# A change to a kernel

A Trainium2 kernel in raw Bass. Each change is traced through the code before it is run; then its result is given, and at the end why.

## The inputs

The reference program's inputs, by name, type and shape:

~~~text
x: float32 [128, 64, 512]
cond_2048: float32 [128, 512]
L0_cond_coupling: float32 [512, 512]
L0_cond_bias: float32 [512]
L1_cond_W_emb: float32 [512, 1024]
L1_cond_b_emb: float32 [1024]
L1_cond_g_norm: float32 [512]
L1_cond_W_qkv: float32 [512, 1536]
L1_cond_g_q: float32 [32]
L1_cond_g_k: float32 [32]
L1_cond_W_out: float32 [512, 512]
~~~

## The kernel

This version passes the check below. Parts that the changes do not touch are left out, as marked.

~~~python
from contextlib import ExitStack
import numpy as np
import concourse.bass as bass
from concourse import mybir
F32 = mybir.dt.float32
F32R = mybir.dt.float32r
I32 = mybir.dt.int32
ALU = mybir.AluOpType
ACT = mybir.ActivationFunctionType
AX = mybir.AxisListType
P = 128
DT, EPSILON, ALPHA, BETA, CLAMP = 0.01, 0.08, 0.7, 0.8, 20.0
HEADS, EPS = 16, 1e-6
STAGES = 4
P_SHIFT = ALPHA / BETA
def rk4_weights():
    q1, q2, q3, q4, p, drive = np.eye(6)
    half = 0.5 * DT
    def dp(q, p_stage):
        return EPSILON * (q - BETA * p_stage)
    p2 = p + half * dp(q1, p)
    p3 = p + half * dp(q2, p2)
# ... lines 23 to 30 left out
    step = [half, half, DT, DT / 6.0]
    return step, [[float(v) for v in b] for b in base], [float(v) for v in p_next]
def fhn_attention_kernel(nc, x, cond, coupling, bias, w_emb, b_emb, g_norm, w_qkv, g_q, g_k, w_out, out):
    B, T, N = x.shape
    C = N // P
    D = N // HEADS
    HG = P // D
    G = HEADS // HG
    HP = HEADS // 2
    PAIRS = B * T // P
    assert B == P and 2 * T == P and C * P == N and G == C
    A_STEP, BASE, P_NEXT = rk4_weights()
    Q1, Q2, Q3, Q4, PP, DR = range(6)
    NEWTON_STEPS = 3
    ROOT_OPS = 4 + 3 * NEWTON_STEPS
    COMBOS = 11
    x1_scratch = nc.dram_tensor("x1_scratch", (B, T, N), F32, kind="Internal").ap()
    qk_scratch = nc.dram_tensor("qk_scratch", (B, T, 2 * N), F32, kind="Internal").ap()
    v_scratch = nc.dram_tensor("v_scratch", (B, 2, T, N), F32, kind="Internal").ap()
    with ExitStack() as ctx:
        def sb(name, shape, dt=F32):
            return ctx.enter_context(nc.sbuf_tensor(name, shape, dt))
        def sem(name):
            return ctx.enter_context(nc.semaphore(name))
        psum = ctx.enter_context(nc.psum_tensor("psum", [P, 8, 512], F32))
# ... lines 56 to 64 left out
        emb_bias = sb("emb_bias", [P, 2 * N])
        gq_col = sb("gq_col", [P, 1])
        gk_col = sb("gk_col", [P, 1])
        gqk_col = sb("gqk_col", [P, 1])
        condT = sb("condT", [P, C, P])
        stage_w = sb("stage_w", [P, C, 3 * N])
# ... lines 71 to 78 left out
        p_state = sb("p_state", [P, N])
# ... lines 80 to 115 left out
        qk_norm = qk_row
        KT_diag = staged[:, 8 * N:12 * N].rearrange("p (g b h k) -> p g b h k", g=G, b=2, h=HG)
        PT = base_all[:, 0:2 * N].rearrange("p (h n) -> p h n", h=HP)
        shifted = base_all[:, 2 * N:4 * N].rearrange("p (h k) -> p h k", h=HEADS)
# ... lines 120 to 122 left out
        QT = sb("QT", [P, G, P])
# ... lines 124 to 127 left out
        o_row, y_copy, oT_hi, oT_lo = xn, xg, xnT_hi, xnT_lo
        cond_in, couple_in, wqkv_in, wout_in, wemb_in, rows_in, gcols_in = (
            sem(n) for n in ("cond_in", "couple_in", "wqkv_in", "wout_in", "wemb_in", "rows_in", "gcols_in"))
        ident_zero, ident_ready, zeros_ready = sem("ident_zero"), sem("ident_ready"), sem("zeros_ready")
        coupT_ready, coup_hi_ready, coup_split = sem("coupT_ready"), sem("coup_hi_ready"), sem("coup_split")
        condT_done, condT_copied = sem("condT_done"), sem("condT_copied")
        emb_done, emb_read, emb_step = sem("emb_done"), sem("emb_read"), sem("emb_step")
        wqkv_hi_ready, wqkv_split = sem("wqkv_hi_ready"), sem("wqkv_split")
        wout_hi_ready, wout_split = sem("wout_hi_ready"), sem("wout_split")
        bias_ready, gqk_ready, gqk_step = sem("bias_ready"), sem("gqk_ready"), sem("gqk_step")
        q_ready, qT_ready, tanh_hi_ready, tanh_ready, tanh_lo_ready, coupled = (
            sem(n) for n in ("q_ready", "qT_ready", "tanh_hi_ready", "tanh_ready", "tanh_lo_ready", "coupled"))
        sq_ready, cube_ready, b_ready, combos = sem("sq_ready"), sem("cube_ready"), sem("b_ready"), sem("combos")
        drive_ready, drive_s_ready, p_s_ready, q1_s_ready = (
            sem(n) for n in ("drive_ready", "drive_s_ready", "p_s_ready", "q1_s_ready"))
# ... lines 143 to 162 left out
        def rows(t):
            return bass.ds(t, 1)
        block = ctx.enter_context(nc.Block())
        @block.sync
        def _(sp):
# ... lines 168 to 176 left out
            for k in range(2):
                sp.dma_start(wemb_nat[1 + k], wemb_rows[:, 2 * k:2 * k + 2, N:2 * N]).then_inc(wemb_in, 16)
            for h in range(HG):
                sp.dma_start(gq_col[h * D:(h + 1) * D, :], g_q.unsqueeze(1)).then_inc(gcols_in, 16)
                sp.dma_start(gk_col[h * D:(h + 1) * D, :], g_k.unsqueeze(1)).then_inc(gcols_in, 16)
            sp.wait_ge(coupT_ready, C)
            sp.dma_start(wqkv_nat, w_qkv.rearrange("(c p) n -> p c n", c=C)).then_inc(wqkv_in, 16)
            sp.wait_ge(emb_done, 1)
            sp.dma_start(wout_f32[:, :, :], w_out.rearrange("(c p) n -> p c n", c=C)).then_inc(wout_in, 16)
            def load_x(t, k):
                sp.wait_ge(x1_ready, t - 1)
                sp.dma_start(x_in[k][:, :], x[:, rows(t), :].rearrange("b o n -> b (o n)")).then_inc(x_loaded[k], 16)
            def store_x1(t):
                sp.wait_ge(x1_ready, t + 1)
                sp.dma_start(x1_scratch[:, rows(t), :].rearrange("b o n -> b (o n)"), x1[:, :]).then_inc(x1_stored, 16)
            def store_qk(t):
                sp.wait_ge(qk_copied, t + 1)
                sp.dma_start(qk_scratch[:, rows(t), :].rearrange("b o n -> b (o n)"), qk_row[:, :]).then_inc(qk_stored, 16)
            def store_v(t):
                sp.wait_ge(v_ready, t + 1)
                sp.dma_start(v_scratch[:, :, rows(t), :].rearrange("b e o n -> b e (o n)"), v_row[:, :, :]).then_inc(v_stored, 16)
            def step(t, k, ahead=True):
                if ahead:
                    load_x(t + 1, 1 - k)
                store_x1(t - 1)
                store_qk(t - 2)
                store_v(t - 2)
# ... lines 204 to 218 left out
            def tile_of(a, i):
                return a[bass.ds(i, 1)]
            def load_qk(i, k):
                sp.dma_start(qk_in[k], tile_of(qk_tok, i).rearrange("o p n -> (o p) n")).then_inc(qk_loaded[k], 16)
            def load_vx(i, k):
                sp.dma_start(v_in[k], tile_of(v_tok, i).rearrange("o p b n -> (o p) b n")).then_inc(v_loaded[k], 16)
                sp.dma_start(x1_in[k][:, :], tile_of(x1_tok, i).rearrange("o p n -> (o p) n")).then_inc(x1_loaded[k], 16)
            def store_y(i, k):
                sp.wait_ge(y_ready, i + 1)
                sp.dma_start(tile_of(y_tok, i).rearrange("o p n -> (o p) n"), y_row[k]).then_inc(y_stored[k], 16)
            def refill_qk(i, k):
                sp.wait_ge(qkn_ready, i - 1)
                load_qk(i, k)
# ... lines 232 to 239 left out
            def steady(i, k, qk=True, first=False, store=True):
                if qk:
                    refill_qk(i + 4, k)
                if not first:
                    sp.wait_ge(O_ready, i)
                    sp.wait_ge(resid_ready, i)
                load_vx(i + 1, 1 - k)
                if store:
                    store_y(i - 2, k)
# ... lines 249 to 260 left out
        def _(pe):
            def couple(n):
                for c in range(C):
                    if c == 0:
                        pe.wait_ge(tanh_hi_ready, n + 1)
                    pe.matmul(ps_couple, tanh_hi[:, c * P:(c + 1) * P], couple_hi[:, c, :], start=(c == 0), stop=False)
                for c in range(C):
                    pe.matmul(ps_couple, tanh_hi[:, c * P:(c + 1) * P], couple_lo[:, c, :], start=False, stop=False)
                for c in range(C):
                    if c == 0:
                        pe.wait_ge(tanh_lo_ready, n + 1)
                    mm = pe.matmul(ps_couple, tanh_lo[:, c * P:(c + 1) * P], couple_hi[:, c, :], start=False, stop=(c == C - 1))
                mm.then_inc(coupled, 1)
            def transpose_q(src, ready, count):
                pe.wait_ge(ready, count)
                for c in range(C):
                    mm = pe.transpose(ps_qT[:, c * P:(c + 1) * P], src[:, c * P:(c + 1) * P], ident[:, :])
                mm.then_inc(qT_ready, 1)
            PRODUCTS = [(a, w, c) for a, w in ((xnT_hi, wqkv_hi), (xnT_hi, wqkv_lo), (xnT_lo, wqkv_hi)) for c in range(C)]
# ... lines 280 to 297 left out
            def transpose_xn(t):
                pe.wait_ge(xn_ready, t + 1)
                for c in range(C):
                    mm = pe.transpose(ps_xnT[:, c * P:(c + 1) * P], xn[:, c * P:(c + 1) * P], ident[:, :])
                mm.then_inc(xnT_ready, 1)
# ... lines 303 to 311 left out
            mm.then_inc(condT_done, 1)
            pe.wait_ge(coup_split, C)
            transpose_q(q[0], q_ready, 1)
            def embed(j):
                half, c = divmod(j, C)
                if j == 0:
                    pe.wait_ge(wemb_in, 48)
                    pe.wait_ge(condT_copied, 1)
                w = wemb_nat[0][:, c, :] if half == 0 else wemb_nat[1 + c // 2][:, c % 2, :]
                mm = pe.matmul(psum[:, 5 + half, :], condT[:, c, :], w,
                               start=(c == 0), stop=(c == C - 1))
                if c == C - 1:
                    mm.then_inc(emb_done, 1)
            BEFORE, AFTER = (5, 5, 5, 5), (5, 2, 5, 4)
            FIRST = (BEFORE[2] + AFTER[2] + BEFORE[3] + AFTER[3], 36 - BEFORE[1] - AFTER[1], 0, BEFORE[2] + AFTER[2])
            assert FIRST[0] + BEFORE[0] + AFTER[0] == FIRST[1]
            def step(t, ahead, fill_two, fill_one, fill_embed=False):
                n = t * STAGES
                for s in range(STAGES):
                    couple(n + s)
                    lo, mid, hi = FIRST[s], FIRST[s] + BEFORE[s], FIRST[s] + BEFORE[s] + AFTER[s]
                    fill = fill_two if s < 2 else fill_one
                    of = t - 2 if s < 2 else t - 1
                    if fill:
                        project(of, lo, mid)
                    if fill_embed:
                        embed(2 * s)
                    if s < STAGES - 1:
                        transpose_q(q[s + 1], q_ready, n + s + 2)
                    elif ahead:
                        transpose_q(qraw, combos, COMBOS * (t + 1) + 1)
                    if fill:
                        project(of, mid, hi)
                    if fill_embed:
                        embed(2 * s + 1)
                    if s == 1 and fill_one:
                        transpose_xn(t - 1)
            assert 2 * STAGES == 2 * C
            step(0, True, False, False, fill_embed=True)
            step(1, True, False, True)
            step(2, True, True, True)
            step(3, True, True, True)
            with pe.Fori(2, T // 2 - 1) as m:
                for k in range(2):
                    step(m * 2 + k, True, True, True)
            step(T - 2, True, True, True)
            step(T - 1, False, True, True)
            project(T - 2, FIRST[0], 36)
            transpose_xn(T - 1)
            project(T - 1, 0, 36)
            def transpose_qk(i):
                pe.wait_ge(qkn_ready, i + 1)
                for g in range(G):
                    pe.transpose(ps_QT[:, g * P:(g + 1) * P], qk_norm[:, g * P:(g + 1) * P], ident[:, :])
                for g in range(G):
                    mm = pe.transpose(ps_KT[:, g * P:(g + 1) * P], qk_norm[:, N + g * P:N + (g + 1) * P], ident[:, :])
                mm.then_inc(QKT_ready, 1)
            def scores(i):
                pe.wait_ge(QT_copied, i + 1)
                pe.wait_ge(KT_copied, i + 1)
                for g in range(G):
                    for b in range(2):
                        mm = pe.matmul(ps_S[b * T:(b + 1) * T, g * HG * T:(g + 1) * HG * T],
                                       QT[:, g, b * T:(b + 1) * T],
                                       KT_diag[:, g, b, :, :].rearrange("p h k -> p (h k)"), start=True, stop=True)
                    if g % (G // 2) == G // 2 - 1:
                        mm.then_inc(S_ready, 1)
            def transpose_probs(i):
                pe.wait_ge(probs_ready, 2 * i + 2)
                for hp in range(HP):
                    mm = pe.transpose(ps_PT[:, hp * P:(hp + 1) * P],
                                      probs[:, 2 * hp:2 * hp + 2, :].rearrange("p h k -> p (h k)"), ident[:, :])
                mm.then_inc(PT_ready, 1)
            def attend(i, k, m, first):
                if not first:
                    pe.wait_ge(oT_lo_ready, i)
                pe.wait_ge(PT_copied, i + 1)
                pe.wait_ge(v_loaded[k], 16 * m + 16)
                for hp in range(HP):
                    for b in range(2):
                        mm = pe.matmul(ps_O[b * T:(b + 1) * T, hp * 2 * D:(hp + 1) * 2 * D],
                                       PT[:, hp, b * T:(b + 1) * T], v_in[k][:, b, hp * 2 * D:(hp + 1) * 2 * D],
                                       start=True, stop=True)
                mm.then_inc(O_ready, 1)
            def transpose_o(i):
                pe.wait_ge(o_ready, i + 1)
                for c in range(C):
                    mm = pe.transpose(ps_O[:, c * P:(c + 1) * P], o_row[:, c * P:(c + 1) * P], ident[:, :])
                mm.then_inc(oT_ready, 1)
            def project_out(i, groups, fresh=False):
                for j in groups:
                    a, w = ((oT_hi, wout_hi), (oT_hi, wout_lo), (oT_lo, wout_hi))[j]
                    if j == 0:
                        if not fresh:
                            pe.wait_ge(Y_copied, i)
                        pe.wait_ge(oT_hi_ready, i + 1)
                    if j == 2:
                        pe.wait_ge(oT_lo_ready, i + 1)
                    for c in range(C):
                        mm = pe.matmul(ps_Y, a[:, c, :], w[:, c, :], start=(j == 0 and c == 0), stop=(j == 2 and c == C - 1))
                    if j == 2:
                        mm.then_inc(Y_ready, 1)
            def pair(i, k, m, first=False, fresh=False, score=True, qk=True):
                if score:
                    scores(i + 1)
                attend(i, k, m, first)
                if not first:
                    project_out(i - 1, (0,), fresh)
                if qk:
                    transpose_qk(i + 2)
                if not first:
                    project_out(i - 1, (1, 2))
                transpose_o(i)
                if score:
                    transpose_probs(i + 1)
            pe.wait_ge(qk_copied, T)
            pe.wait_ge(v_ready, T)
            transpose_qk(0)
            scores(0)
            transpose_qk(1)
            transpose_probs(0)
            pe.wait_ge(wout_split, 1)
            pair(0, 0, 0, first=True)
            pair(1, 1, 0, fresh=True)
            with pe.Fori(1, PAIRS // 2 - 1) as m:
                for k in range(2):
                    pair(m * 2 + k, k, m)
            pair(PAIRS - 2, 0, PAIRS // 2 - 1, qk=False)
            pair(PAIRS - 1, 1, PAIRS // 2 - 1, score=False, qk=False)
            project_out(PAIRS - 1, (0, 1, 2))
        @block.scalar
        def _(act):
            def square_q(n, src):
                act.wait_ge(q_ready, n + 1)
                act.activation(ps_cube, src, ACT.Square).then_inc(sq_ready, 1)
            def tanh(n):
                act.wait_ge(qT_ready, n + 1)
                act.activation(tanh_hi[:, :], ps_qT, ACT.Tanh).then_inc(tanh_hi_ready, 1)
                act.activation(ps_tanh, ps_qT, ACT.Tanh).then_inc(tanh_ready, 1)
            def scale_drive(t, first=False):
                act.wait_ge(drive_ready, t + 1)
                if not first:
                    act.wait_ge(pd_ready, 4 * t)
                for n, f in enumerate((BASE[0][DR], BASE[2][DR], BASE[3][DR])):
                    o = act.activation(drive_s[n][:, :], drive[:, :], ACT.Copy, scale=f)
                o.then_inc(drive_s_ready, 1)
            def scale_p(t, lo, hi, first=False):
                if lo == 0:
                    act.wait_ge(combos, COMBOS * t - 2 if not first else 1)
                for s in range(lo, hi):
                    if s == 3 and not first:
                        act.wait_ge(pd_ready, 4 * t)
                    act.activation(p_s[s], p_state[:, :], ACT.Copy, scale=BASE[s][PP]).then_inc(p_s_ready, 1)
            def scale_q1(t, lo, hi, first=False):
                if lo == 1 and not first:
                    act.wait_ge(base_ready, 4 * t)
                for s in range(lo, hi):
                    act.activation(q1_s[s - 1][:, :], q[0][:, :], ACT.Copy, scale=BASE[s][Q1]).then_inc(q1_s_ready, 1)
            def square_x1(t):
                act.wait_ge(x1_ready, t + 1)
                act.activation(sq_dump, x1[:, :], ACT.Square, accum_out=sumsq[:, :]).then_inc(sumsq_ready, 1)
            def copy_qk(t, first=False):
                act.wait_ge(qkv_done, 3 * t + 2)
                if first:
                    act.wait_ge(emb_done, 2)
                else:
                    act.wait_ge(qk_stored, 16 * t)
                act.activation(qk_row[:, :], psum[:, 5:7, :].rearrange("p a n -> p (a n)"), ACT.Copy).then_inc(qk_copied, 1)
            def split_xnT(t):
                act.wait_ge(xnT_ready, t + 1)
                act.activation(xnT_hi[:, :, :].rearrange("p c n -> p (c n)"), ps_xnT, ACT.Copy).then_inc(xnT_hi_ready, 1)
            def copy_v(t, first=False):
                act.wait_ge(qkv_done, 3 * t + 3)
                if not first:
                    act.wait_ge(v_stored, 16 * t)
                else:
                    act.wait_ge(zeros_ready, 1)
                v = ps_qkv[2].rearrange("p (h e d) -> p h e d", e=2, d=D)
                for e in range(2):
                    o = act.activation(v_row[:, e, :].rearrange("p (h e d) -> p h e d", e=2, d=D)[:, :, e, :],
                                       v[:, :, e, :], ACT.Copy)
                o.then_inc(v_ready, 1)
            for c in range(C):
                act.wait_ge(coupT_ready, c + 1)
                act.activation(couple_hi[:, c, :], psum[:, c, :], ACT.Copy).then_inc(coup_hi_ready, 1)
            act.wait_ge(condT_done, 1)
            act.activation(condT[:, :, :].rearrange("p c n -> p (c n)"), psum[:, 4, :], ACT.Copy).then_inc(condT_copied, 1)
            act.wait_ge(coup_split, C)
            scale_p(0, 0, 3, first=True)
            scale_drive(0, first=True)
            def step(t, last, fill_two, fill_one, two_first=False, first=False, between=None):
                n = t * STAGES
                tanh(n)
                square_q(n, q[0][:, :])
                scale_q1(t, 1, 2, first)
                scale_p(t, 3, 4, first)
                if fill_one:
                    square_x1(t - 1)
                scale_q1(t, 2, 3)
                if between:
                    between(0)
                square_q(n + 1, q[1][:, :])
                tanh(n + 1)
                scale_q1(t, 3, 4)
                if between:
                    between(1)
                if fill_two:
                    copy_qk(t - 2, two_first)
                square_q(n + 2, q[2][:, :])
                tanh(n + 2)
                if fill_one:
                    split_xnT(t - 1)
                if between:
                    between(2)
                if fill_two:
                    copy_v(t - 2, two_first)
                square_q(n + 3, q[3][:, :])
                tanh(n + 3)
                if not last:
                    scale_p(t + 1, 0, 1)
                    scale_drive(t + 1)
                    scale_p(t + 1, 1, 3)
            def hi_wqkv(part):
                cols = slice(part * N, (part + 1) * N)
                act.wait_ge(wqkv_in, 16)
                act.activation(wqkv_hi[:, :, cols], wqkv_nat[:, :, cols], ACT.Copy).then_inc(wqkv_hi_ready, 1)
            step(0, False, False, False, first=True)
            step(1, False, False, True, between=hi_wqkv)
            step(2, False, True, True, two_first=True)
            step(3, False, True, True)
            with act.Fori(2, T // 2 - 1) as m:
                for k in range(2):
                    step(m * 2 + k, False, True, True)
            step(T - 2, False, True, True)
            step(T - 1, True, True, True)
            square_x1(T - 1)
            copy_qk(T - 2)
            copy_v(T - 2)
            split_xnT(T - 1)
            act.wait_ge(wout_in, 16)
            act.activation(wout_hi[:, :, :], wout_f32[:, :, :], ACT.Copy).then_inc(wout_hi_ready, 1)
            copy_qk(T - 1)
            copy_v(T - 1)
            def copy_KT(i):
                act.wait_ge(QKT_ready, i + 1)
                for h in range(HG):
                    r = slice(h * D, (h + 1) * D)
                    o = act.activation(KT_diag[r, :, :, h, :], ps_KT[r, :].rearrange("p (g b k) -> p g b k", g=G, b=2), ACT.Copy)
                o.then_inc(KT_copied, 1)
            def scale_QT(i):
                act.activation(QT[:, :, :].rearrange("p g n -> p (g n)"), ps_QT, ACT.Copy, scale=gqk_col[:, 0:1]).then_inc(QT_copied, 1)
            def square_qk(i, k, m, first=False):
                act.wait_ge(qk_loaded[k], 16 * m + 16)
                if not first:
                    act.wait_ge(qk_sum_ready, i)
                act.activation(qk_sq, qk_in[k], ACT.Square).then_inc(qk_sq_ready, 1)
            def exp(i, first=False):
                if not first:
                    act.wait_ge(PT_ready, i)
                    act.wait_ge(sum_ready, 2 * i)
                for half in range(2):
                    h = slice(half * HP, (half + 1) * HP)
                    act.wait_ge(shifted_ready, 2 * i + half + 1)
                    act.activation(probs[:, h, :], shifted[:, h, :], ACT.Exp).then_inc(probs_ready, 1)
            def copy_PT(i):
                act.wait_ge(PT_ready, i + 1)
                act.activation(base_all[:, 0:2 * N], ps_PT, ACT.Copy).then_inc(PT_copied, 1)
            def split_oT(i):
                act.wait_ge(oT_ready, i + 1)
                act.activation(oT_hi[:, :, :].rearrange("p c n -> p (c n)"), ps_O, ACT.Copy).then_inc(oT_hi_ready, 1)
            def copy_Y(i, first=False):
                act.wait_ge(Y_ready, i + 1)
                if not first:
                    act.wait_ge(y_ready, i)
                act.activation(y_copy[:, :], ps_Y, ACT.Copy).then_inc(Y_copied, 1)
            def pair(i, k, m, score=True, qk=True, square=True, first=False, fresh=False):
                if score:
                    exp(i + 1)
                if qk:
                    copy_KT(i + 2)
                    scale_QT(i + 2)
                split_oT(i)
                if square:
                    square_qk(i + 4, k, m + 2)
                if score:
                    copy_PT(i + 1)
                if not first:
                    copy_Y(i - 1, fresh)
            square_qk(0, 0, 0, first=True)
            square_qk(1, 1, 0)
            act.wait_ge(zeros_ready, 2)
            act.wait_ge(gqk_ready, 1)
            copy_KT(0)
            scale_QT(0)
            square_qk(2, 0, 1)
            exp(0, first=True)
            copy_KT(1)
            scale_QT(1)
            copy_PT(0)
            square_qk(3, 1, 1)
            pair(0, 0, 0, first=True)
            pair(1, 1, 0, fresh=True)
            with act.Fori(1, PAIRS // 2 - 2) as m:
                for k in range(2):
                    pair(m * 2 + k, k, m)
            for i in range(PAIRS - 4, PAIRS - 2):
                pair(i, i % 2, i // 2, square=False)
            pair(PAIRS - 2, 0, 0, qk=False, square=False)
            pair(PAIRS - 1, 1, 0, score=False, qk=False, square=False)
            copy_Y(PAIRS - 1)
        @block.vector
        def _(dve):
            stt = dve.scalar_tensor_tensor
            def cube(n, src):
                dve.wait_ge(sq_ready, n + 1)
                stt(ps_cube, ps_cube, -3.0, src, ALU.add, ALU.mult).then_inc(cube_ready, 1)
            def tanh_split(n):
                dve.wait_ge(tanh_ready, n + 1)
                dve.tensor_tensor(tanh_lo[:, :], ps_tanh, tanh_hi[:, :].bitcast(F32), ALU.subtract).then_inc(tanh_lo_ready, 1)
            def b_of(n, s):
                dve.wait_ge(cube_ready, n + 1)
                stt(b_term[:, :], ps_cube, -A_STEP[s] / 3.0, base[s][:, :], ALU.mult, ALU.add).then_inc(b_ready, 1)
            def combine(dst, src, w, add):
                return stt(dst[:, :], src[:, :], w, add[:, :], ALU.mult, ALU.add)
            def next_q(n, s, dst, done):
                dve.wait_ge(b_ready, n + 1)
                dve.wait_ge(coupled, n + 1)
                stt(dst[:, :], ps_couple, A_STEP[s], b_term[:, :], ALU.mult, ALU.add).then_inc(done, 1)
            def norm_x(t):
                dve.wait_ge(rms_ready, t + 1)
                stt(xg[:, :], x1[:, :], rms[:, 0:1], gs_row[:, :], ALU.mult, ALU.mult).then_inc(xg_ready, 1)
            def split_xnT(t):
                dve.wait_ge(xnT_hi_ready, t + 1)
                flat = "p c n -> p (c n)"
                dve.tensor_tensor(xnT_lo[:, :, :].rearrange(flat), ps_xnT, xnT_hi[:, :, :].bitcast(F32).rearrange(flat),
                                  ALU.subtract).then_inc(xnT_lo_ready, 1)
            dve.wait_ge(cond_in, 16)
            dve.tensor_copy(q[0][:, :], q[1][:, :]).then_inc(q_ready, 1)
            dve.tensor_scalar(p_state[:, :], q[1][:, :], -P_SHIFT, None, ALU.add).then_inc(combos, 1)
            dve.wait_ge(rows_in, 48)
            dve.tensor_scalar(bias_row[:, :], bias_row[:, :], -P_SHIFT, None, ALU.add).then_inc(bias_ready, 1)
            for c in range(C):
                dve.wait_ge(coup_hi_ready, c + 1)
                dve.tensor_tensor(couple_lo[:, c, :], psum[:, c, :], couple_hi[:, c, :].bitcast(F32), ALU.subtract).then_inc(coup_split, 1)
            dve.wait_ge(gcols_in, 16 * 2 * HG)
            dve.tensor_tensor(gqk_col[:, :], gq_col[:, :], gk_col[:, :], ALU.mult).then_inc(gqk_step, 1)
            dve.wait_ge(gqk_step, 1)
            dve.tensor_scalar(gqk_col[:, :], gqk_col[:, :], float(D) * float(D) ** -0.5, None, ALU.mult).then_inc(gqk_ready, 1)
            def scale_and_shift():
                dve.wait_ge(emb_done, 2)
                dve.tensor_tensor(shift_row[:, :], psum[:, 6, :], emb_bias[:, N:2 * N], ALU.add).then_inc(emb_read, 1)
                dve.tensor_tensor(emb_bias[:, 0:N], psum[:, 5, :], emb_bias[:, 0:N], ALU.add).then_inc(emb_read, 1)
                dve.wait_ge(emb_read, 2)
                stt(gs_row[:, :], emb_bias[:, 0:N], 1.0, gs_row[:, :], ALU.add, ALU.mult).then_inc(emb_step, 1)
                dve.wait_ge(emb_step, 1)
                dve.tensor_scalar(gs_row[:, :], gs_row[:, :], float(np.sqrt(N)), None, ALU.mult).then_inc(emb_step, 1)
                dve.wait_ge(emb_step, 2)
            def lo_wqkv(part):
                cols = slice(part * N, (part + 1) * N)
                dve.wait_ge(wqkv_hi_ready, part + 1)
                dve.tensor_tensor(wqkv_lo[:, :, cols], wqkv_nat[:, :, cols], wqkv_hi[:, :, cols].bitcast(F32),
                                  ALU.subtract).then_inc(wqkv_split, 1)
            def step(t, fill_one, between=(None,) * STAGES):
                n = t * STAGES
                c0 = COMBOS * t + 1
                if fill_one:
                    dve.wait_ge(combos, c0)
                dve.tensor_scalar(p_sum[:, :], p_state[:, :], P_NEXT[PP], None, ALU.mult).then_inc(combos, 1)
                dve.wait_ge(combos, c0 + 1)
                dve.wait_ge(q_ready, n + 1)
                combine(p_sum, q[0], P_NEXT[Q1], p_sum).then_inc(combos, 1)
                tanh_split(n)
                cube(n, q[0][:, :])
                dve.wait_ge(base_ready, 4 * t + 1)
                b_of(n, 0)
                if between[0]:
                    between[0]()
                next_q(n, 0, q[1], q_ready)
                dve.wait_ge(q_ready, n + 2)
                dve.wait_ge(combos, c0 + 2)
                combine(p_sum, q[1], P_NEXT[Q2], p_sum).then_inc(combos, 1)
                cube(n + 1, q[1][:, :])
                tanh_split(n + 1)
                dve.wait_ge(base_ready, 4 * t + 2)
                b_of(n + 1, 1)
                if fill_one:
                    norm_x(t - 1)
                dve.wait_ge(base_ready, 4 * t + 3)
                combine(base[2], q[1], BASE[2][Q2], base[2]).then_inc(combos, 1)
                if between[1]:
                    between[1]()
                next_q(n + 1, 1, q[2], q_ready)
                dve.wait_ge(combos, c0 + 3)
                dve.wait_ge(q_ready, n + 3)
                combine(p_sum, q[2], P_NEXT[Q3], p_sum).then_inc(combos, 1)
                cube(n + 2, q[2][:, :])
                tanh_split(n + 2)
                dve.wait_ge(combos, c0 + 4)
                b_of(n + 2, 2)
                if fill_one:
                    split_xnT(t - 1)
                dve.wait_ge(base_ready, 4 * t + 4)
                combine(base[3], q[1], BASE[3][Q2], base[3]).then_inc(combos, 1)
                if between[2]:
                    between[2]()
                next_q(n + 2, 2, q[3], q_ready)
                dve.wait_ge(q_ready, n + 4)
                dve.wait_ge(combos, c0 + 5)
                combine(p_sum, q[3], P_NEXT[Q4], p_sum).then_inc(combos, 1)
                cube(n + 3, q[3][:, :])
                dve.wait_ge(combos, c0 + 7)
                dve.wait_ge(p_s_ready, 4 * t + 4)
                dve.tensor_scalar(p_state[:, :], p_sum[:, :], CLAMP - P_SHIFT, -CLAMP - P_SHIFT, ALU.min, ALU.max).then_inc(combos, 1)
                dve.wait_ge(combos, c0 + 6)
                combine(base[3], q[2], BASE[3][Q3], base[3]).then_inc(combos, 1)
                tanh_split(n + 3)
                dve.wait_ge(combos, c0 + 9)
                combine(base[3], q[3], BASE[3][Q4], base[3]).then_inc(combos, 1)
                dve.wait_ge(combos, c0 + 10)
                b_of(n + 3, 3)
                if between[3]:
                    between[3]()
                next_q(n + 3, 3, qraw, combos)
                dve.wait_ge(combos, c0 + 11)
                if fill_one:
                    dve.wait_ge(x1_ready, t)
                dve.tensor_scalar(q[0][:, :], qraw[:, :], CLAMP, -CLAMP, ALU.min, ALU.max).then_inc(q_ready, 1)
            step(0, False)
            step(1, True, between=(scale_and_shift, lambda: lo_wqkv(0), lambda: lo_wqkv(1), lambda: lo_wqkv(2)))
            with dve.Fori(1, T // 2) as m:
                for k in range(2):
                    step(m * 2 + k, True)
            norm_x(T - 1)
            split_xnT(T - 1)
            dve.wait_ge(wout_hi_ready, 1)
            dve.tensor_tensor(wout_lo[:, :, :], wout_f32[:, :, :], wout_hi[:, :, :].bitcast(F32), ALU.subtract).then_inc(wout_split, 1)
            def sum_qk(i):
                dve.wait_ge(qk_sq_ready, i + 1)
                dve.tensor_reduce(head_sum[:, :], qk_sq.rearrange("p (h d) -> p h d", d=D), AX.X, ALU.add).then_inc(qk_sum_ready, 1)
            def head_root(i, lo=0, hi=ROOT_OPS):
                r0 = ROOT_OPS * i
                for j in range(lo, hi):
                    if j == 0:
                        dve.wait_ge(qk_sum_ready, i + 1)
                        o = dve.tensor_scalar(head_eps[:, :], head_sum[:, :], D * EPS, None, ALU.add)
                    elif j == 1:
                        o = dve.tensor_scalar(head_half[:, :], head_sum[:, :], D * EPS, -0.5, ALU.add, ALU.mult)
                    elif j == 2:
                        dve.wait_ge(qk_root, r0 + 1)
                        o = dve.tensor_scalar(head_tmp[:, :].bitcast(I32), head_eps[:, :].bitcast(I32), 1, None,
                                              ALU.logical_shift_right)
                    elif j == 3:
                        dve.wait_ge(qk_root, r0 + 3)
                        if not (isinstance(i, int) and i == 0):
                            dve.wait_ge(qkn_ready, i)
                        o = dve.tensor_scalar(head_rms[:, :].bitcast(I32), head_tmp[:, :].bitcast(I32), -1.0,
                                              float(0x5F3759DF), ALU.mult, ALU.add)
                    else:
                        dve.wait_ge(qk_root, r0 + j)
                        if j % 3 == 1:
                            o = dve.tensor_tensor(head_tmp[:, :], head_rms[:, :], head_rms[:, :], ALU.mult)
                        elif j % 3 == 2:
                            o = dve.tensor_tensor(head_tmp[:, :], head_tmp[:, :], head_half[:, :], ALU.mult)
                        else:
                            o = stt(head_rms[:, :], head_tmp[:, :], 1.5, head_rms[:, :], ALU.add, ALU.mult)
                    o.then_inc(qk_root, 1)
            S = ps_S.rearrange("p (h k) -> p h k", k=T)
            halves = [slice(half * HP, (half + 1) * HP) for half in range(2)]
            def row_max(i, half):
                h = halves[half]
                dve.wait_ge(S_ready, 2 * i + half + 1)
                dve.tensor_reduce(neg_max[:, h], S[:, h, :], AX.X, ALU.max, negate=True).then_inc(max_ready, 1)
            def shift(i, half):
                h = halves[half]
                dve.wait_ge(max_ready, 2 * i + half + 1)
                dve.tensor_tensor(shifted[:, h, :], S[:, h, :], neg_max[:, h].unsqueeze(2).to_broadcast([P, HP, T]),
                                  ALU.add).then_inc(shifted_ready, 1)
            def sum_probs(i, half):
                h = halves[half]
                dve.wait_ge(probs_ready, 2 * i + half + 1)
                dve.tensor_reduce(row_sum[:, h], probs[:, h, :], AX.X, ALU.add).then_inc(sum_ready, 1)
            def invert_sum(i):
                dve.wait_ge(sum_ready, 2 * i + 2)
                dve.reciprocal(row_rcp[:, :], row_sum[:, :]).then_inc(rcp_ready, 1)
            def norm_o(i, first=False):
                dve.wait_ge(rcp_ready, i + 1)
                dve.wait_ge(O_ready, i + 1)
                if not first:
                    dve.wait_ge(resid_ready, i)
                dve.tensor_tensor(o_row[:, :].rearrange("p (h d) -> p h d", d=D), ps_O.rearrange("p (h d) -> p h d", d=D),
                                  row_rcp[:, :].unsqueeze(2).to_broadcast([P, HEADS, D]), ALU.mult).then_inc(o_ready, 1)
            def split_oT(i):
                dve.wait_ge(oT_hi_ready, i + 1)
                flat = "p c n -> p (c n)"
                dve.tensor_tensor(oT_lo[:, :, :].rearrange(flat), ps_O, oT_hi[:, :, :].bitcast(F32).rearrange(flat),
                                  ALU.subtract).then_inc(oT_lo_ready, 1)
            def pair(i, score=True, root=True, first=False):
                def small(lo, hi):
                    if root:
                        head_root(i + 3, lo, hi)
                if score:
                    row_max(i + 1, 0)
                    row_max(i + 1, 1)
                    shift(i + 1, 0)
                    shift(i + 1, 1)
                if root:
                    sum_qk(i + 3)
                small(0, 2)
                norm_o(i, first)
                small(2, 3)
                if score:
                    sum_probs(i + 1, 0)
                    small(3, 4)
                    sum_probs(i + 1, 1)
                    small(4, 5)
                    invert_sum(i + 1)
                small(5, 8)
                split_oT(i)
                small(8, ROOT_OPS)
            sum_qk(0)
            head_root(0)
            sum_qk(1)
            head_root(1)
            for half in range(2):
                row_max(0, half)
                shift(0, half)
            sum_qk(2)
            head_root(2)
            sum_probs(0, 0)
            sum_probs(0, 1)
            invert_sum(0)
            pair(0, first=True)
            with dve.Fori(0, (PAIRS - 4) // 4) as m:
                for k in range(4):
                    pair(m * 4 + (k + 1))
            pair(PAIRS - 3, root=False)
            pair(PAIRS - 2, root=False)
            pair(PAIRS - 1, score=False, root=False)
        @block.gpsimd
        def _(pool):
            def add(dst, a, b):
                return pool.tensor_tensor(dst[:, :], a[:, :], b[:, :], ALU.add)
            def add_p(t, s, first=False):
                if s == 0:
                    pool.wait_ge(drive_s_ready, t + 1)
                if s == 3 and not first:
                    pool.wait_ge(b_ready, 4 * t)
                pool.wait_ge(p_s_ready, 4 * t + s + 1)
                pool.tensor_tensor(base[s], drive_s[(0, 0, 1, 2)[s]][:, :], p_s[s], ALU.add).then_inc(pd_ready, 1)
            def add_q1(t, s):
                if s == 0:
                    pool.wait_ge(q_ready, 4 * t + 1)
                    src = q[0]
                else:
                    pool.wait_ge(q1_s_ready, 3 * t + s)
                    src = q1_s[s - 1]
                pool.wait_ge(pd_ready, 4 * t + s + 1)
                add(base[s], base[s], src).then_inc(base_ready, 1)
            def make_drive(t, k, m, first=False):
                pool.wait_ge(x_loaded[k], 16 * m + 16)
                if not first:
                    pool.wait_ge(drive_s_ready, t)
                add(drive, x_in[k], bias_row).then_inc(drive_ready, 1)
            def make_x1(t, k, first=False):
                pool.wait_ge(q_ready, 4 * t + 5)
                if not first:
                    pool.wait_ge(x1_stored, 16 * t)
                add(x1, x_in[k], q[0]).then_inc(x1_ready, 1)
            def rms_x(t, first=False):
                pool.wait_ge(sumsq_ready, t + 1)
                if first:
                    pool.wait_ge(half_ready, 2)
                pool.tensor_tensor(sumsq_eps[:, :], sumsq[:, :], eps_col[:, :], ALU.add).then_inc(sumsq_eps_ready, 1)
                pool.wait_ge(sumsq_eps_ready, t + 1)
                pool.tensor_tensor(rms[:, :], sumsq_eps[:, :], minus_half[:, :], ALU.pow).then_inc(rms_ready, 1)
            def shift_x(t, first=False):
                pool.wait_ge(xg_ready, t + 1)
                if not first:
                    pool.wait_ge(xnT_ready, t)
                add(xn, xg, shift_row).then_inc(xn_ready, 1)
            pool.memset(ident[:, :], 0.0).then_inc(ident_zero, 1)
            pool.wait_ge(ident_zero, 1)
            pool.affine_select(out=ident[:, :], in_=ident[:, :], compare_op=ALU.not_equal, fill=1.0,
                               base=0, pattern=[[-1, P]], channel_multiplier=1).then_inc(ident_ready, 1)
            pool.memset(minus_half[:, :], -0.5).then_inc(half_ready, 1)
            pool.memset(eps_col[:, :], N * EPS).then_inc(half_ready, 1)
            pool.wait_ge(bias_ready, 1)
            make_drive(0, 0, 0, first=True)
            add_p(0, 0)
            add_p(0, 1)
            def step(t, k, m, last, fill_one, x_first=False):
                add_q1(t, 0)
                if fill_one:
                    make_x1(t - 1, 1 - k, x_first)
                add_q1(t, 1)
                if fill_one:
                    rms_x(t - 1, x_first)
                add_p(t, 2)
                add_q1(t, 2)
                if fill_one:
                    if x_first:
                        pool.wait_ge(emb_read, 2)
                    shift_x(t - 1, x_first)
                add_p(t, 3, first=not fill_one)
                add_q1(t, 3)
                if not last:
                    make_drive(t + 1, 1 - k, m + k)
                    add_p(t + 1, 0)
                    add_p(t + 1, 1)
# ... lines 921 to 934 left out
            def residual(i, k, m, fresh=False):
                pool.wait_ge(o_ready, i + 1)
                if not fresh:
                    pool.wait_ge(y_ready, i - 1)
                pool.wait_ge(x1_loaded[k], 16 * m + 16)
                add(resid[k], o_row, x1_in[k]).then_inc(resid_ready, 1)
            def add_y(i, k, m, fresh=False):
                pool.wait_ge(resid_ready, i + 1)
                pool.wait_ge(Y_copied, i + 1)
                if not fresh:
                    pool.wait_ge(y_stored[k], 16 * m)
                pool.tensor_tensor(y_row[k], resid[k][:, :], y_copy[:, :], ALU.add).then_inc(y_ready, 1)
            def norm_qk(i, k, first=False):
                pool.wait_ge(qk_root, ROOT_OPS * (i + 1))
                if not first:
                    pool.wait_ge(QKT_ready, i)
                pool.tensor_tensor(qk_norm[:, :].rearrange("p (h d) -> p h d", d=D), qk_in[k].rearrange("p (h d) -> p h d", d=D),
                                   head_rms[:, :].unsqueeze(2).to_broadcast([P, 2 * HEADS, D]), ALU.mult).then_inc(qkn_ready, 1)
            norm_qk(0, 0, first=True)
            norm_qk(1, 1)
            norm_qk(2, 0)
            def pair(i, k, m, fresh=False):
                residual(i, k, m, fresh=isinstance(i, int) and i == 1)
                norm_qk(i + 3, 1 - k)
                add_y(i - 1, 1 - k, m - 1 + k, fresh)
# ... lines 960 to 972 left out
_INS = ["x", "cond_2048", "L0_cond_coupling", "L0_cond_bias", "L1_cond_W_emb", "L1_cond_b_emb", "L1_cond_g_norm",
        "L1_cond_W_qkv", "L1_cond_g_q", "L1_cond_g_k", "L1_cond_W_out"]
def kernel(**inputs):
# ... lines 976 to 981 left out
    for name in _INS:
        a = _np.ascontiguousarray(inputs[name])
        arrays[f"in_{name}"] = a
        args.append(nc.dram_tensor(f"in_{name}", a.shape, _mybir.dt.from_np(a.dtype), kind="ExternalInput").ap())
    shape = inputs["x"].shape
    args.append(nc.dram_tensor("out_0", shape, _mybir.dt.float32, kind="ExternalOutput").ap())
# ... lines 988 to 991 left out
~~~

## The check

Each version is built for the chip and then run in the instruction-level simulator with its race detector on. The run must end, and the outputs must be finite and agree with the reference within bounds. A version can fail by a data race, a semaphore race, a deadlock, NaN or inf, wrong values, a read of memory that it has not written, or a refusal by the build. The simulator fills memory that was never written with NaN and refuses most reads of bytes that still belong to an earlier tile.

## Change 1, to the kernel above

~~~diff
--- before.py
+++ after.py
@@ -496,9 +496,9 @@
                 act.activation(couple_hi[:, c, :], psum[:, c, :], ACT.Copy).then_inc(coup_hi_ready, 1)
             act.wait_ge(condT_done, 1)
             act.activation(condT[:, :, :].rearrange("p c n -> p (c n)"), psum[:, 4, :], ACT.Copy).then_inc(condT_copied, 1)
-            act.wait_ge(coup_split, C)
             scale_p(0, 0, 3, first=True)
             scale_drive(0, first=True)
+            act.wait_ge(coup_split, C)
             def step(t, last, fill_two, fill_one, two_first=False, first=False, between=None):
                 n = t * STAGES
                 tanh(n)
@@ -653,10 +653,6 @@
             for c in range(C):
                 dve.wait_ge(coup_hi_ready, c + 1)
                 dve.tensor_tensor(couple_lo[:, c, :], psum[:, c, :], couple_hi[:, c, :].bitcast(F32), ALU.subtract).then_inc(coup_split, 1)
-            dve.wait_ge(gcols_in, 16 * 2 * HG)
-            dve.tensor_tensor(gqk_col[:, :], gq_col[:, :], gk_col[:, :], ALU.mult).then_inc(gqk_step, 1)
-            dve.wait_ge(gqk_step, 1)
-            dve.tensor_scalar(gqk_col[:, :], gqk_col[:, :], float(D) * float(D) ** -0.5, None, ALU.mult).then_inc(gqk_ready, 1)
             def scale_and_shift():
                 dve.wait_ge(emb_done, 2)
                 dve.tensor_tensor(shift_row[:, :], psum[:, 6, :], emb_bias[:, N:2 * N], ALU.add).then_inc(emb_read, 1)
@@ -666,6 +662,11 @@
                 dve.wait_ge(emb_step, 1)
                 dve.tensor_scalar(gs_row[:, :], gs_row[:, :], float(np.sqrt(N)), None, ALU.mult).then_inc(emb_step, 1)
                 dve.wait_ge(emb_step, 2)
+            def head_gains():
+                dve.wait_ge(gcols_in, 16 * 2 * HG)
+                dve.tensor_tensor(gqk_col[:, :], gq_col[:, :], gk_col[:, :], ALU.mult).then_inc(gqk_step, 1)
+                dve.wait_ge(gqk_step, 1)
+                dve.tensor_scalar(gqk_col[:, :], gqk_col[:, :], float(D) * float(D) ** -0.5, None, ALU.mult).then_inc(gqk_ready, 1)
             def lo_wqkv(part):
                 cols = slice(part * N, (part + 1) * N)
                 dve.wait_ge(wqkv_hi_ready, part + 1)
@@ -736,7 +737,7 @@
                 if fill_one:
                     dve.wait_ge(x1_ready, t)
                 dve.tensor_scalar(q[0][:, :], qraw[:, :], CLAMP, -CLAMP, ALU.min, ALU.max).then_inc(q_ready, 1)
-            step(0, False)
+            step(0, False, between=(head_gains, None, None, None))
             step(1, True, between=(scale_and_shift, lambda: lo_wqkv(0), lambda: lo_wqkv(1), lambda: lo_wqkv(2)))
             with dve.Fori(1, T // 2) as m:
                 for k in range(2):
~~~

### Trace

1. The hunks, in order.
 - ACT: `act.wait_ge(coup_split, C)` moves from before `scale_p(0, 0, 3, first=True)` and `scale_drive(0, first=True)` to after them. Touched: `p_s[0..2]`, `drive_s[0..2]`, semaphores `p_s_ready`, `drive_s_ready`.
 - DVE prologue: the four `gqk_col` lines leave, with the waits `gcols_in >= 16*2*HG` and `gqk_step >= 1`.
 - DVE: the same four lines become `head_gains()`.
 - DVE: `step(0, False)` gets `between=(head_gains, None, None, None)`.

2. ACT hunk. Does anything moved ahead need the couple split? `scale_p(0,0,3)` waits `combos >= 1`, met by the `p_state` write, and writes `p_s`. `scale_drive` waits `drive_ready >= 1`, from Pool's `make_drive(0,...)`, which needs `bias_ready` and `x_loaded[0]`. Pool reads both results, so they are in SBUF, not PSUM. DVE's split reads `psum[:, c, :]` and `couple_hi`, and writes `couple_lo`; all three products stay needed or belong to PSUM. The PSUM writers `ps_tanh` and `ps_cube` remain behind the moved wait. The declaration of `p_s` is left out, so its exact bytes are not visible. No printed line shows a clash.

3. Can the ACT move form a cycle? DVE's split waits only for `coup_hi_ready`, which ACT gives before these lines. `bias_ready` comes from DVE before the split. Pool's drive needs neither `coup_split` nor `gqk_ready`. No cycle.

4. `head_gains` at its new place. In step 0, DVE runs `b_of(0, 0)`, then `head_gains`, then `next_q(0, 0, q[1], q_ready)`. The gain DMAs are issued by SP before `sp.wait_ge(coupT_ready, C)`, so `gcols_in` reaches `16*2*HG` without DVE. The multiply increments `gqk_step` to 1, the next wait meets it, and the scaling increments `gqk_ready`. The reader, `scale_QT`, runs after `act.wait_ge(gqk_ready, 1)`. Each runs once, since only step 0 has this tuple. `gq_col`, `gk_col` and `gqk_col` are separate `sb` tensors. This closes.

5. Which waits left the prologue with the block? `dve.wait_ge(gqk_step, 1)` was met by a DVE instruction issued after every earlier DVE prologue write; the DVE queue is strict FIFO. That wait therefore stood behind the completion of the writes of `q[0]`, `p_state`, `bias_row` and `couple_lo`. Each one's later reader on DVE must be tested without it.

6. `q[0]`: step 0 has `dve.wait_ge(q_ready, n + 1)`, that is 1, before `combine(p_sum, q[0], ...)`. The prologue copy increments `q_ready`. Closed. `bias_row` is read by Pool after `bias_ready`; `couple_lo` is read by PE after `coup_split`. Closed.

7. `p_state`: written by `dve.tensor_scalar(p_state[:, :], q[1][:, :], -P_SHIFT, ...).then_inc(combos, 1)`, making `combos` 1. First DVE reader: `dve.tensor_scalar(p_sum[:, :], p_state[:, :], P_NEXT[PP], ...)` in step 0. The guard ahead of it is `if fill_one: dve.wait_ge(combos, c0)` with c0 = 1. Step 0 passes `fill_one` False, so no wait is emitted. `combos >= 2` comes only after the read.

8. Does another wait carry that completion? Between write and read, DVE now waits for `rows_in >= 48`, from row DMAs, and `coup_hi_ready >= 1..C`. The latter comes from ACT after `coupT_ready`, raised by PE's coupling transposes; ACT's own `combos` wait comes later in its stream. PE's lines that raise `coupT_ready` are partly left out, as are SP's row loads. The printed waits carry nothing from DVE's `combos`.

9. Do the intervening instructions suffice? The `bias_row` add and C `tensor_tensor` instructions lie between. The Trainium skill, on VectorE, says its DRAIN does not make a same-engine read-after-write safe; it also reports that one intervening DVE op removed the measured stale read. So silicon values may well be right, yet no completion wait orders the two accesses, and FIFO issue is not that order. A race detector that follows semaphores sees the write and read of `p_state` unordered.

10. Later trips: for t = 1, `combos >= 12` precedes the read of `p_state`; for t = 2, 23; for the last, `11*(T-1)+1`. Only step 0 is exposed. At step 0's end, the clamp write to `p_state` waits `combos >= c0 + 7` and `p_s_ready >= 4`, so it is guarded against earlier readers.

11. Weighing. The ACT move and the gains' new place hold. The removed `gqk_step` wait was the only printed wait covering the first `p_state` read after its write on DVE. The forecast is a data race on `p_state` at the start of step 0. The remaining doubt is an unseen chain or a detector that accepts the distance between these instructions.

Verdict before the run: it fails with a data race (chance of passing: 14 in 100).

### Result

The version failed with a data race.

~~~text
RaceCondition: Single-core race (core 0)
READ(p_state) without proper synchronization with prior op WRITE(p_state) which is DVE instruction #2, but this READ is only synchronized with DVE instructions through #0.
Prior Instruction I-2427 : DVE TensorScalarPtr out=[dt.float32@p_state_set:[[512, 128], [1, 512]]] in=[dt.float32@q2_set:[[512, 128], [1, 512]], -0.8749999999999999] op0=AluOpType.add reverse0=False op1=AluOpType.bypass reverse1=False apply_transpose=False is_tensor_scalar_addr=False is_scalar_tensor_tensor=False is_tensor_tensor_scan=False negate_second_output=False  update:S[combos]++1
Current Instruction I-2438 : DVE TensorScalarPtr out=[dt.float32@p_sum_set:[[512, 128], [1, 512]]] in=[dt.float32@p_state_set:[[512, 128], [1, 512]], 0.9993602047563164] op0=AluOpType.mult reverse0=False op1=AluOpType.bypass reverse1=False apply_transpose=False is_tensor_scalar_addr=False is_scalar_tensor_tensor=False is_tensor_tensor_scan=False negate_second_output=False  update:S[combos]++1
~~~

## Trying a fix

Step 7 found it: DVE instruction #2, I-2427, is the `p_state` write that raises `combos` to 1, and I-2438 is step 0's `p_state` read, synchronized only through #0. The repair must wait for `combos` at 1 on DVE; the existing guard, made unconditional, supplies exactly that.

~~~diff
--- before.py
+++ after.py
@@ -676,6 +676,5 @@
                 n = t * STAGES
                 c0 = COMBOS * t + 1
-                if fill_one:
-                    dve.wait_ge(combos, c0)
+                dve.wait_ge(combos, c0)
                 dve.tensor_scalar(p_sum[:, :], p_state[:, :], P_NEXT[PP], None, ALU.mult).then_inc(combos, 1)
                 dve.wait_ge(combos, c0 + 1)
~~~

In step 0 `c0` is 1, and the only earlier increment is the `p_state` write itself, so the wait is satisfiable and orders the read. Every later `combos` increment then follows the counted one, and later trips keep their waits. `q[0]` and `couple_lo` have their own semaphores. The remaining risk is an overlap in left-out declarations, such as `p_s`, exposed by the moved ACT wait; it looks small. Chance of passing: 92 in 100.

The patched version passed the check.

The run confirms that the race on `p_state` is gone with both moves kept; the patched version was not run on a chip. The patch cures the fault: it adds one wait, in step 0, since `step(1, True, ...)` and the loop already had theirs. That the repair "must" wait for `combos` at 1 was too strict: any DVE wait before the read that covers the `p_state` write would order it, as the old wait on the later `gqk_step` did. No run tested the ACT move or `head_gains` alone, so neither is proven apart from the other.

## Why change 1 failed

The rule comes from the message: queue order alone does not order a DVE read after a DVE write. The Trainium skill likewise says that VectorE's DRAIN does not make it safe. Before the change, the `gqk_step` wait protected the read without naming `p_state`.

On a chip, the `bias_row` add and C couple-split subtractions lie between the two accesses. The skill reports that one intervening DVE op removed its measured stale reads, so wrong data is unlikely, though this version was not run on a chip.

The trace in hindsight. The forecast was right, and by the right cause. Steps 5 and 7 decide the case, and both hold. Recounted: c0 is 1, 12 and 23 for t = 0, 1, 2, as steps 7 and 10 have it. Step 5 leans on "strict FIFO" for completion, which the skill states for the queue; that the old wait did count for the checker is borne out by the passing kernel. Step 2 left the bytes of `p_s` open, step 4 did not mention the left-out SP lines ahead of the gain DMAs, and step 8 rested partly on unseen PE and SP lines. The message settles step 8; the patched version keeps both moves and passes, which settles the other two for the simulator.

To carry over. When a same-engine wait on DVE is moved or removed, list every earlier DVE read and write that the wait also covered, and check that some wait or explicit drain still orders each later conflicting DVE access after it, on the first trip too, where a flag such as `fill_one` may leave a wait out.
